# A change to a kernel

A Trainium2 kernel in raw Bass. Each change is traced through the code before it is run; then its result is given, and at the end why.

## The inputs

From the reference program:

~~~python
kernel_name = 'mk_seq_preln_d1_jaxref_r4_a3904e'
_drawn_inputs = setup_inputs
def setup_inputs(seed: int=0):
    np.random.seed(seed)
    _w = jnp.asarray
    def _L0_attn_setup():
        import jax, jax.numpy as jnp
        from jax import lax
        import numpy as np
        B, S, D = (4, 512, 256)
        D_INNER, D_STATE, D_CONV = (512, 16, 4)
        def silu(v):
            return v * jax.nn.sigmoid(v)
        key = jax.random.key(seed)
        ks = jax.random.split(key, 7)
        return {'x': jax.random.normal(ks[0], (B, S, D), jnp.float32), 'w_in': jax.random.normal(ks[1], (D, 2 * D_INNER), jnp.float32) * 0.02, 'conv_w': jax.random.normal(ks[2], (D_INNER, 1, D_CONV), jnp.float32) * 0.1, 'conv_b': jax.random.normal(ks[3], (D_INNER,), jnp.float32) * 0.01, 'w_B': jax.random.normal(ks[4], (D_INNER, D_STATE), jnp.float32) * 0.02, 'w_C': jax.random.normal(ks[5], (D_STATE, D_INNER), jnp.float32) * 0.02, 'w_out': jax.random.normal(ks[6], (D_INNER, D), jnp.float32) * 0.02}
    _L0_attn_in = _L0_attn_setup()
    def _L0_ffn_setup():
        import jax, jax.numpy as jnp
        import numpy as np
        TOP_K = 2
        key = jax.random.key(seed)
        ks = jax.random.split(key, 6)
        B, S, D, E = (8, 1024, 256, 8)
        s = 1.0 / np.sqrt(D)
        return {'x': jax.random.normal(ks[0], (B, S, D), dtype=jnp.float32), 'Wr': jax.random.normal(ks[1], (D, E), dtype=jnp.float32) * s, 'br': jnp.zeros((E,), dtype=jnp.float32), 'W1': jax.random.normal(ks[2], (E, D, D), dtype=jnp.float32) * s, 'b1': jnp.zeros((E, D), dtype=jnp.float32), 'W2': jax.random.normal(ks[3], (E, D, D), dtype=jnp.float32) * s, 'b2': jnp.zeros((E, D), dtype=jnp.float32)}
    _L0_ffn_in = _L0_ffn_setup()
    _d = {'L0_attn_x': _L0_attn_in['x'], 'L0_attn_w_in': _L0_attn_in['w_in'], 'L0_attn_conv_w': _L0_attn_in['conv_w'], 'L0_attn_conv_b': _L0_attn_in['conv_b'], 'L0_attn_w_B': _L0_attn_in['w_B'], 'L0_attn_w_C': _L0_attn_in['w_C'], 'L0_attn_w_out': _L0_attn_in['w_out'], 'L0_ffn_Wr': _L0_ffn_in['Wr'], 'L0_ffn_br': _L0_ffn_in['br'], 'L0_ffn_W1': _L0_ffn_in['W1'], 'L0_ffn_b1': _L0_ffn_in['b1'], 'L0_ffn_W2': _L0_ffn_in['W2'], 'L0_ffn_b2': _L0_ffn_in['b2']}
    _x0 = _d['L0_attn_x']
    _d['L0_attn_x'] = jax.random.normal(jax.random.fold_in(jax.random.key(seed), 1), (8, 1024, 256), dtype=_x0.dtype)
    del _x0
    return _d
def setup_inputs(seed=0):
    import zlib
    import numpy as np
    out = dict(_drawn_inputs(seed))
    spreads = {'L0_ffn_br': (0.0, 0.1), 'L0_ffn_b1': (0.0, 0.8), 'L0_ffn_b2': (0.0, 2.0)}
    factors = {'L0_attn_w_in': 8.0,
     'L0_attn_conv_w': 8.0,
     'L0_attn_conv_b': 8.0,
     'L0_attn_w_B': 8.0,
     'L0_attn_w_C': 8.0,
     'L0_attn_w_out': 8.0,
     'L0_ffn_Wr': 3.65,
     'L0_ffn_W1': 3.131,
     'L0_ffn_W2': 2.772}
    for name, (base, spread) in spreads.items():
        noise = np.random.default_rng([zlib.crc32(name.encode()), seed]).standard_normal(out[name].shape)
        drawn = base * np.exp(spread * noise) if base else spread * noise
        out[name] = jnp.asarray(drawn.astype(out[name].dtype))
    for name, factor in factors.items():
        out[name] = (out[name] * factor).astype(out[name].dtype)
    return out
~~~

## The kernel

This version passes the check below. Parts that the changes do not touch are left out, as marked.

~~~python
from contextlib import ExitStack
import concourse.bass as bass
from concourse import mybir
ALU = mybir.AluOpType
ACT = mybir.ActivationFunctionType
F32 = mybir.dt.float32
F32R = mybir.dt.float32r
U32 = mybir.dt.uint32
P = 128
DECAY, GAIN = 0.9, 0.1
EPS = 1e-5
TOP_K = 2
def build_block(nc, x, w_in, conv_w, conv_b, w_B, w_C, w_out, Wr, br, W1, b1, W2, b2, out):
    B, S, D = x.shape
    DI = w_out.shape[0]
    NST = w_B.shape[1]
    TAPS = conv_w.shape[2]
    E = Wr.shape[1]
    CH = 512
    PER = S // CH
    NC = B * PER
    TT = CH // P
    KD = D // P
    JD = DI // P
    JF = TOP_K * KD
    HALO = TAPS - 1
    REP = P // (2 * NST)
    assert PER == 2 and TT == 4 and KD == 2 and JD == 4 and JF == 4 and NST == 16 and E == 8
    x_t = x.rearrange("b s d -> (b s) d").rearrange("(c n p) d -> c p n d", p=P, n=TT)
    out_t = out.rearrange("b s d -> (b s) d").rearrange("(c n p) d -> c p n d", p=P, n=TT)
    with ExitStack() as ctx:
        def sb(name, shape, dt=F32):
            return ctx.enter_context(nc.sbuf_tensor(name, shape, dt))
        def sem(name):
            return ctx.enter_context(nc.semaphore(name))
        ident = sb("ident", [P, P])
        decay = sb("decay", [P, CH])
        w_in_hi, w_in_lo = sb("w_in_hi", [P, KD, 2 * DI], F32R), sb("w_in_lo", [P, KD, 2 * DI], F32R)
        w_out_hi, w_out_lo = sb("w_out_hi", [P, JD, D], F32R), sb("w_out_lo", [P, JD, D], F32R)
        b_mix = sb("b_mix", [P, JD, P], F32R)
        c_mix = sb("c_mix", [P, DI], F32R)
        wb_raw = sb("wb_raw", [P, JD, NST])
        tap_w = sb("tap_w", [P, JD, TAPS])
        tap_b = sb("tap_b", [P, JD])
        w_router = sb("w_router", [P, KD, E])
        b_router = sb("b_router", [1, E])
        w1_all, w2_all = sb("w1_all", [P, E, KD * D]), sb("w2_all", [P, E, KD * D])
        b1_all = sb("b1_all", [P, E, KD])
        b2_all = sb("b2_all", [P, E, D])
        w1_hi, w1_lo = sb("w1_hi", [P, TOP_K, KD * D], F32R), sb("w1_lo", [P, TOP_K, KD * D], F32R)
        w2_hi, w2_lo = sb("w2_hi", [P, TOP_K, KD * D], F32R), sb("w2_lo", [P, TOP_K, KD * D], F32R)
        b1_sel = sb("b1_sel", [P, TOP_K, KD])
        b2_sel = sb("b2_sel", [P, D])
        scores = sb("scores", [1, E])
        best = sb("best", [1, 8])
        expert = sb("expert", [1, 8], U32)
        x_in = sb("x_in", [P, TT, D])
        x_mid = sb("x_mid", [P, 2, TT, D])
        normed = sb("normed", [P, TT, D])
# ... lines 60 to 69 left out
        conv = sb("conv", [P, JD, CH + HALO])
        xc_hi, xc_lo = sb("xc_hi", [P, JD, CH], F32R), sb("xc_lo", [P, JD, CH], F32R)
        gate = sb("gate", [P, JD, CH])
        y_hi, y_lo = sb("y_hi", [P, JD, CH], F32R), sb("y_lo", [P, JD, CH], F32R)
        state = sb("state", [P, 2, CH])
        state_mix = sb("state_mix", [P, CH], F32R)
        hid = sb("hid", [P, JF, CH])
        hid_hi, hid_lo = sb("hid_hi", [P, JF, CH], F32R), sb("hid_lo", [P, JF, CH], F32R)
        turn = [ctx.enter_context(nc.psum_tensor(f"turn{k}", [P, CH], F32)) for k in range(KD)]
        tok = [ctx.enter_context(nc.psum_tensor(f"tok{h}", [P, CH], F32)) for h in range(2)]
        blk = [ctx.enter_context(nc.psum_tensor(f"blk{j}", [P, CH], F32)) for j in range(JD)]
        w_loaded = sem("w_loaded")
        win_loaded = sem("win_loaded")
        e_loaded = sem("e_loaded")
        x_loaded = sem("x_loaded")
        res_loaded = [sem("res_loaded0"), sem("res_loaded1")]
        consts_set = sem("consts_set")
        w_hi_set = sem("w_hi_set")
        w_lo_set = sem("w_lo_set")
        stat1_step, stat2_step = sem("stat1_step"), sem("stat2_step")
        stats1_ready = sem("stats1_ready")
        stats2_ready = sem("stats2_ready")
        rstd1_set, rstd2_set = sem("rstd1_set"), sem("rstd2_set")
        norm1_ready = sem("norm1_ready")
        norm2_ready = sem("norm2_ready")
        turned1, turned2 = sem("turned1"), sem("turned2")
# ... lines 96 to 111 left out
        mixed = sem("mixed")
        mid_set = sem("mid_set")
        b2_added = sem("b2_added")
        first_set = sem("first_set")
        scored = sem("scored")
        route_step = sem("route_step")
        halved = sem("halved")
        w1_hi_set, w1_lo_set = sem("w1_hi_set"), sem("w1_lo_set")
        w2_hi_set, w2_lo_set = sem("w2_hi_set"), sem("w2_lo_set")
        b1_set = sem("b1_set")
        b2_set = sem("b2_set")
        up_ready = sem("up_ready")
        gelu_set = sem("gelu_set")
        g_hi = sem("g_hi")
        g_lo = sem("g_lo")
        down_ready = sem("down_ready")
        done = sem("done")
        stored = [sem("stored0"), sem("stored1")]
        passed = sem("passed")
        NW = 7 + P // NST
        raw_in, raw_out, raw_c = gate[:], hid[:, 0:JD * D // CH, :], conv[:, 0, 0:DI]
        block = ctx.enter_context(nc.Block())
        def steps(eng, prologue, step, epilogue):
            prologue()
            with eng.Fori(0, NC // 2 - 1) as i:
                step(i * 2, 0, i, True)
                step(i * 2 + 1, 1, i, True)
            step(NC - 2, 0, NC // 2 - 1, False)
            epilogue()
        @block.sync
        def _(sp):
            sp.dma_start(x_in[:], x_t[0]).then_inc(x_loaded, 16)
            sp.dma_start(raw_in.rearrange("p j c -> p (j c)").rearrange("p (k c) -> p k c", k=KD),
                         w_in.rearrange("(k p) c -> p k c", p=P)).then_inc(win_loaded, 16)
            sp.dma_start(tap_w[:], conv_w.rearrange("(j p) o t -> p j (o t)", p=P)).then_inc(w_loaded, 16)
            with nc.allow_non_contiguous_dma(reason="small transposed loads, once"):
                sp.dma_start(tap_b[:], conv_b.rearrange("(j p) -> p j", p=P)).then_inc(w_loaded, 16)
                sp.dma_start(b1_all[:], b1.rearrange("e (k p) -> p e k", p=P)).then_inc(w_loaded, 16)
            sp.dma_start(wb_raw[:], w_B.rearrange("(j p) s -> p j s", p=P)).then_inc(w_loaded, 16)
            for r in range(P // NST):
                sp.dma_start(raw_c[r * NST:(r + 1) * NST, :], w_C).then_inc(w_loaded, 16)
            sp.dma_start(raw_out.rearrange("p h c -> p (h c)").rearrange("p (j c) -> p j c", j=JD),
                         w_out.rearrange("(j p) c -> p j c", p=P)).then_inc(win_loaded, 16)
            sp.dma_start(x_mid[:, 0], x_t[0]).then_inc(res_loaded[0], 16)
            sp.wait_ge(norm1_ready, 1)
            sp.dma_start(x_in[:], x_t[1]).then_inc(x_loaded, 16)
            sp.dma_start(w_router[:], Wr.rearrange("(k p) e -> p k e", p=P)).then_inc(w_loaded, 16)
            sp.dma_start(b_router[:], br.rearrange("(o e) -> o e", o=1)).then_inc(w_loaded, 16)
            sp.dma_start(w1_all[:].rearrange("p e (k d) -> p e k d", k=KD),
                         W1.rearrange("e (k p) d -> p e k d", p=P)).then_inc(e_loaded, 16)
            sp.dma_start(w2_all[:].rearrange("p e (k d) -> p e k d", k=KD),
                         W2.rearrange("e (k p) d -> p e k d", p=P)).then_inc(e_loaded, 16)
            sp.dma_start(b2_all[:], b2.rearrange("(o e) d -> o e d", o=1).broadcast_to([P, E, D])).then_inc(w_loaded, 16)
            sp.dma_start(x_mid[:, 1], x_t[1]).then_inc(res_loaded[1], 16)
            def fetch(c):
                sp.wait_ge(norm1_ready, c)
                sp.dma_start(x_in[:], x_t[c]).then_inc(x_loaded, 16)
            def store(f, q):
                sp.wait_ge(done, f * 2 + 4)
                sp.dma_start(out_t[f], x_mid[:, q]).then_inc(stored[q], 16)
            def refill(c, q, seq):
                sp.wait_ge(stored[q], seq * 16)
                sp.dma_start(x_mid[:, q], x_t[c]).then_inc(res_loaded[q], 16)
            def step(f, q, seq, ahead):
                if ahead:
                    fetch(f + 3)
                store(f, q)
                refill(f + 2, q, seq + 1)
            fetch(2)
            with sp.Fori(0, NC // 2 - 2) as i:
                step(i * 2, 0, i, True)
                step(i * 2 + 1, 1, i, True)
            step(NC - 4, 0, NC // 2 - 2, True)
            step(NC - 3, 1, NC // 2 - 2, False)
            store(NC - 2, 0)
            store(NC - 1, 1)
            for q in range(2):
                sp.wait_ge(stored[q], 16 * (NC // 2))
        @block.gpsimd
        def _(pool):
            nc.gpsimd.memset(minus_half[:], -0.5).then_inc(consts_set, 1)
            nc.gpsimd.memset(ident[:], 0.0).then_inc(consts_set, 1)
            nc.gpsimd.memset(decay[:], DECAY).then_inc(consts_set, 1)
            pool.wait_ge(consts_set, 3)
            nc.gpsimd.affine_select(out=ident[:], in_=ident[:], compare_op=ALU.not_equal, fill=1.0, base=0,
                                    pattern=[[-1, P]], channel_multiplier=1).then_inc(consts_set, 1)
            pool.wait_ge(consts_set, 4)
            def pow1(c):
                pool.wait_ge(stats1_ready, c + 1)
                nc.gpsimd.tensor_tensor(rstd1[:], var_eps1[:], minus_half[:], ALU.pow).then_inc(rstd1_set, 1)
            def norm1(c):
                pool.wait_ge(rstd1_set, c + 1)
                pool.sem_inc(passed, 1)
                for n in range(TT):
                    ins = nc.gpsimd.tensor_scalar(normed[:, n, :], x_in[:, n, :], neg_mean[:, n:n + 1],
                                                  rstd1[:, n:n + 1], ALU.add, ALU.mult)
                ins.then_inc(norm1_ready, 1)
            def pow2(f, h):
                pool.wait_ge(stats2_ready, f * 2 + h + 1)
                n = slice(2 * h, 2 * h + 2)
                nc.gpsimd.tensor_tensor(rstd2[:, n], var_eps2[:, n], minus_half[:, n], ALU.pow).then_inc(rstd2_set, 1)
            def split_conv(a, js):
                for j in js:
                    pool.wait_ge(xc_hi_set, a * JD + j + 1)
                    nc.gpsimd.tensor_tensor(xc_lo[:, j, :], conv[:, j, 0:CH], xc_hi[:, j, :].bitcast(F32),
                                            ALU.subtract).then_inc(xc_lo_set, 1)
            def choose(seq):
                pool.wait_ge(halved, 1)
                pool.wait_ge(route_step, seq * 3 + 3)
                pool.sem_inc(passed, 1)
                chosen = [nc.gpsimd.value_load(expert[0:1, t:t + 1], min_val=0, max_val=E - 1) for t in range(TOP_K)]
                for t in range(TOP_K):
                    raw = w2_all[:, bass.ds(chosen[t], 1), :].rearrange("p o c -> p (o c)")
                    nc.gpsimd.tensor_copy(w2_hi[:, t, :], raw).then_inc(w2_hi_set, 1)
                    pool.wait_ge(w2_hi_set, seq * TOP_K + t + 1)
                    pool.sem_inc(passed, 1)
                    nc.gpsimd.tensor_tensor(w2_lo[:, t, :], raw, w2_hi[:, t, :].bitcast(F32),
                                            ALU.subtract).then_inc(w2_lo_set, 1)
                rows = [b2_all[:, bass.ds(e, 1), :].rearrange("p o d -> p (o d)") for e in chosen]
                nc.gpsimd.tensor_tensor(b2_sel[:], rows[0], rows[1], ALU.add).then_inc(b2_set, 1)
            def split_y(a):
                for j in range(JD):
                    pool.wait_ge(y_hi_set, a * JD + j + 1)
                    nc.gpsimd.tensor_tensor(y_lo[:, j, :], gate[:, j, :], y_hi[:, j, :].bitcast(F32),
                                            ALU.subtract).then_inc(y_lo_set, 1)
            def add_b2(f, q, seq):
                if q == 0:
                    pool.wait_ge(b2_set, seq + 1)
                pool.wait_ge(norm2_ready, f * 2 + 2)
                for n in range(TT):
                    ins = nc.gpsimd.tensor_tensor(x_mid[:, q, n, :], x_mid[:, q, n, :], b2_sel[:], ALU.add)
                ins.then_inc(b2_added, 1)
            def prologue():
                pow1(0)
                norm1(0)
                pow1(1)
                pool.wait_ge(turned1, KD)
                norm1(1)
                split_conv(0, range(JD))
                pool.wait_ge(e_loaded, 32)
                pool.wait_ge(w_loaded, 16 * NW)
                for e in range(E):
                    nc.gpsimd.tensor_scalar(w2_all[:, e, :], w2_all[:, e, :], 1.0 / TOP_K, None, ALU.mult)
                    ins = nc.gpsimd.tensor_scalar(b2_all[:, e, :], b2_all[:, e, :], 1.0 / TOP_K, None, ALU.mult)
                ins.then_inc(halved, 1)
                split_y(0)
            def step(f, q, seq, more):
                a = f + 1
                split_conv(a, (0, 1))
                pow2(f, 0)
                split_conv(a, (2,))
                pow2(f, 1)
                split_conv(a, (3,))
                if q == 0:
                    choose(seq)
                if q == 1:
                    add_b2(f, q, seq)
                if more:
                    pow1(a + 1)
                    pool.wait_ge(turned2, f * KD + KD)
                    norm1(a + 1)
                if q == 0:
                    add_b2(f, q, seq)
                split_y(a)
            def epilogue():
                f = NC - 1
                pow2(f, 0)
                pow2(f, 1)
                add_b2(f, 1, None)
            steps(pool, prologue, step, epilogue)
        @block.scalar
        def _(act):
            def hi(dst, src, scale=1.0):
                return nc.scalar.activation(dst, src, ACT.Copy, scale=scale)
            act.wait_ge(win_loaded, 32)
            hi(w_in_hi[:].rearrange("p k c -> p (k c)"), raw_in.rearrange("p j c -> p (j c)")).then_inc(w_hi_set, 1)
            hi(w_out_hi[:].rearrange("p k c -> p (k c)"), raw_out.rearrange("p h c -> p (h c)")).then_inc(w_hi_set, 1)
            act.wait_ge(w_loaded, 16 * NW)
            nc.scalar.activation(state[:, 0, :], raw_c, ACT.Copy, scale=GAIN).then_inc(w_hi_set, 1)
            act.wait_ge(w_hi_set, 3)
            hi(c_mix[:], state[:, 0, :]).then_inc(w_hi_set, 1)
            for r in range(REP):
                hi(b_mix[:, :, 2 * r * NST:(2 * r + 1) * NST], wb_raw[:]).then_inc(w_hi_set, 1)
            def turn1_hi(c):
                for k in range(KD):
                    act.wait_ge(turned1, c * KD + k + 1)
                    hi(xn1_hi[:, k, :], turn[k][:]).then_inc(t1_hi, 1)
            def turn2_hi(f):
                for k in range(KD):
                    act.wait_ge(turned2, f * KD + k + 1)
                    hi(xn2_hi[:, k, :], turn[k][:]).then_inc(t2_hi, 1)
            def first_token(seq):
                act.wait_ge(turned_first, seq + 1)
                for k in range(KD):
                    hi(first_tok[:, k:k + 1], turn[k][:, 0:1]).then_inc(first_set, 1)
            def first_taps(a):
                act.wait_ge(edge_set, a + 1)
                for j in range(JD):
                    act.wait_ge(xp_ready, a * JD + j + 1)
                    nc.scalar.activation(conv[:, j, HALO:HALO + CH], blk[j][:], ACT.Identity, bias=tap_b[:, j:j + 1],
                                         scale=tap_w[:, j, 0:1]).then_inc(tap_first, 1)
            def silu(a, j):
                act.wait_ge(tap_added, a * JD * HALO + (j // 2) * 2 * HALO + 2 * (HALO - 1) + j % 2 + 1)
                nc.scalar.activation(conv[:, j, 0:CH], conv[:, j, 0:CH], ACT.Silu).then_inc(silu_set, 1)
            def silu_hi(a, j):
                act.wait_ge(silu_set, a * JD + j + 1)
                hi(xc_hi[:, j, :], conv[:, j, 0:CH]).then_inc(xc_hi_set, 1)
            def gates(a, j):
                act.wait_ge(z_ready, a * JD + j + 1)
                nc.scalar.activation(gate[:, j, :], blk[j][:], ACT.Silu).then_inc(gate_set, 1)
            def warm(func):
                nc.scalar.activation(unused[:], minus_half[0:1, 0:1], func)
            def choose_w1(e, t):
                hi(w1_hi[:, t, :], w1_all[:, bass.ds(e, 1), :].rearrange("p o c -> p (o c)")).then_inc(w1_hi_set, 1)
            def gelus(f):
                for j in range(JF + 1):
                    if j < JF:
                        act.wait_ge(up_ready, f * JF + j + 1)
                        nc.scalar.activation(hid[:, j, :], blk[j][:], ACT.Gelu,
                                             bias=b1_sel[:, j // KD, j % KD:j % KD + 1]).then_inc(gelu_set, 1)
                    if j > 0:
                        act.wait_ge(gelu_set, f * JF + j)
                        hi(hid_hi[:, j - 1, :], hid[:, j - 1, :]).then_inc(g_hi, 1)
            def state_hi(a, qa):
                act.wait_ge(scanned, a + 1)
                hi(state_mix[:], state[:, qa, :]).then_inc(h_hi, 1)
            def y_his(a):
                for j in range(JD):
                    act.wait_ge(y_set, a * JD + j + 1)
                    hi(y_hi[:, j, :], gate[:, j, :]).then_inc(y_hi_set, 1)
            def prologue():
                turn1_hi(0)
                act.wait_ge(consts_set, 1)
                act.wait_ge(w_lo_set, 4 + REP)
                first_taps(0)
                for j in range(JD):
                    silu(0, j)
                    silu_hi(0, j)
                for j in range(JD):
                    gates(0, j)
                state_hi(0, 0)
                turn1_hi(1)
                y_his(0)
            def step(f, q, seq, more):
                a, qa = f + 1, 1 - q
                first_taps(a)
                silu(a, 0)
                silu(a, 1)
                silu_hi(a, 0)
                silu_hi(a, 1)
                gates(a, 0)
                silu(a, 2)
                silu(a, 3)
                silu_hi(a, 2)
                if q == 0:
                    first_token(seq)
                silu_hi(a, 3)
                gates(a, 1)
                gates(a, 2)
                if q == 0:
                    act.wait_ge(e_loaded, 32)
                    act.wait_ge(route_step, seq * 3 + 3)
                    act.sem_inc(passed, 1)
                    chosen = [nc.scalar.value_load(expert[0:1, t:t + 1], min_val=0, max_val=E - 1) for t in range(TOP_K)]
                    choose_w1(chosen[0], 0)
                gates(a, 3)
                turn2_hi(f)
                if q == 0:
                    choose_w1(chosen[1], 1)
                warm(ACT.Gelu)
                state_hi(a, qa)
                if q == 0:
                    act.wait_ge(b1_set, seq + 1)
                gelus(f)
                y_his(a)
                if more:
                    turn1_hi(a + 1)
                warm(ACT.Silu)
            def epilogue():
                turn2_hi(NC - 1)
                gelus(NC - 1)
            steps(act, prologue, step, epilogue)
        @block.vector
        def _(dve):
            def lo(dst, src, hi):
                return nc.vector.tensor_tensor(dst, src, hi.bitcast(F32), ALU.subtract)
            dve.sem_inc(done, 2)
            def stats1(c):
                dve.wait_ge(x_loaded, c * 16 + 16)
                for n in range(TT):
                    ins = nc.vector.bn_stats(stats1_t[:, n, :], x_in[:, n, :])
                ins.then_inc(stat1_step, 1)
                if not (isinstance(c, int) and c == 0):
                    dve.wait_ge(norm1_ready, c)
                dve.wait_ge(stat1_step, c * 2 + 1)
                dve.sem_inc(passed, 1)
                for n in range(TT):
                    ins = nc.vector.bn_aggr(mean_var1[:, n, :], stats1_t[:, n, :])
                ins.then_inc(stat1_step, 1)
                dve.wait_ge(stat1_step, c * 2 + 2)
                nc.vector.tensor_scalar(neg_mean[:], mean_var1[:, :, 0], -1.0, None, ALU.mult)
                nc.vector.tensor_scalar(var_eps1[:], mean_var1[:, :, 1], EPS, None, ALU.add).then_inc(stats1_ready, 1)
            def residual(f, q, seq, h):
                if h == 0:
                    dve.wait_ge(res_loaded[q], seq * 16 + 16)
                dve.wait_ge(mixed, f * 2 + h + 1)
                rows = x_mid[:, q, 2 * h:2 * h + 2, :].rearrange("p n d -> p (n d)")
                nc.vector.tensor_tensor(rows, tok[h][:], rows, ALU.add).then_inc(mid_set, 1)
# ... lines 420 to 437 left out
            def norm2(f, q, h):
                dve.wait_ge(rstd2_set, f * 2 + h + 1)
                for n in (2 * h, 2 * h + 1):
                    ins = nc.vector.tensor_scalar(normed[:, n, :], x_mid[:, q, n, :], mean_var2[:, n, 0:1],
                                                  rstd2[:, n:n + 1], ALU.subtract, ALU.mult)
                ins.then_inc(norm2_ready, 1)
            def turn1_lo(c):
                for k in range(KD):
                    dve.wait_ge(t1_hi, c * KD + k + 1)
                    lo(xn1_lo[:, k, :], turn[k][:], xn1_hi[:, k, :]).then_inc(t1_lo, 1)
            def turn2_lo(f):
                for k in range(KD):
                    dve.wait_ge(t2_hi, f * KD + k + 1)
                    lo(xn2_lo[:, k, :], turn[k][:], xn2_hi[:, k, :]).then_inc(t2_lo, 1)
            def tap(a, j, t):
                if t == 1:
                    dve.wait_ge(tap_first, a * JD + j + 1)
                else:
                    dve.wait_ge(tap_added, a * JD * HALO + j // 2 * 2 * HALO + (t - 2) * 2 + j % 2 + 1)
                cols = conv[:, j, HALO - t:HALO - t + CH]
                nc.vector.scalar_tensor_tensor(cols, blk[j][:], tap_w[:, j, t:t + 1], cols, ALU.mult,
                                               ALU.add).then_inc(tap_added, 1)
            def taps(a, pair):
                for t in range(1, TAPS):
                    tap(a, 2 * pair, t)
                    tap(a, 2 * pair + 1, t)
            def hidden_lo(f):
                for j in range(JF):
                    dve.wait_ge(g_hi, f * JF + j + 1)
                    lo(hid_lo[:, j, :], hid[:, j, :], hid_hi[:, j, :]).then_inc(g_lo, 1)
            def edge(c, opens):
                if opens:
                    src = tap_b[:].rearrange("p (j o) -> p j o", o=1).broadcast_to([P, JD, HALO])
                else:
                    src = conv[:, :, CH:CH + HALO]
                if not (isinstance(c, int) and c == 0):
                    dve.wait_ge(xc_lo_set, c * JD)
                nc.vector.tensor_copy(conv[:, :, 0:HALO], src).then_inc(edge_set, 1)
            def scan(a, qa):
                dve.wait_ge(u_ready, a + 1)
                start = 0.0 if qa == 0 else state[:, 0, CH - 1:CH]
                nc.vector.tensor_tensor_scan(state[:, qa, :], decay[:], tok[1][:], start, ALU.mult,
                                             ALU.add).then_inc(scanned, 1)
            def state_lo(a, qa):
                dve.wait_ge(h_hi, a + 1)
                lo(state_mix[P // 2:P, :], state[P // 2:P, qa, :], state_mix[P // 2:P, :]).then_inc(h_lo, 1)
            def ys(a):
                for j in range(JD):
                    dve.wait_ge(c_ready, a * JD + j + 1)
                    nc.vector.tensor_tensor(gate[:, j, :], blk[j][:], gate[:, j, :], ALU.mult).then_inc(y_set, 1)
            def finish(f, q, h):
                dve.wait_ge(down_ready, f * 2 + h + 1)
                dve.wait_ge(b2_added, f + 1)
                rows = x_mid[:, q, 2 * h:2 * h + 2, :].rearrange("p n d -> p (n d)")
                nc.vector.tensor_tensor(rows, tok[h][:], rows, ALU.add).then_inc(done, 1)
            def route(seq):
                dve.wait_ge(scored, seq + 1)
                nc.vector.tensor_tensor(scores[:], tok[0][0:1, 0:E], b_router[:], ALU.add).then_inc(route_step, 1)
                dve.wait_ge(route_step, seq * 3 + 1)
                dve.sem_inc(passed, 1)
                nc.vector.max(best[:], scores[:]).then_inc(route_step, 1)
                dve.wait_ge(route_step, seq * 3 + 2)
                dve.sem_inc(passed, 1)
                nc.vector.max_index(expert[:], best[:], scores[:]).then_inc(route_step, 1)
            def read_choice(seq):
                dve.wait_ge(e_loaded, 32)
                dve.wait_ge(route_step, seq * 3 + 3)
                dve.sem_inc(passed, 1)
                return [nc.vector.value_load(expert[0:1, t:t + 1], min_val=0, max_val=E - 1) for t in range(TOP_K)]
            def choose_w1(seq, chosen, t):
                dve.wait_ge(w1_hi_set, seq * TOP_K + t + 1)
                lo(w1_lo[:, t, :], w1_all[:, bass.ds(chosen[t], 1), :].rearrange("p o c -> p (o c)"),
                   w1_hi[:, t, :]).then_inc(w1_lo_set, 1)
            def choose_b1(seq, chosen):
                for t, e in enumerate(chosen):
                    ins = nc.vector.tensor_copy(b1_sel[:, t, :], b1_all[:, bass.ds(e, 1), :].rearrange("p o k -> p (o k)"))
                ins.then_inc(b1_set, 1)
            def prologue():
                stats1(0)
                dve.wait_ge(w_hi_set, 1)
                lo(w_in_lo[:].rearrange("p k c -> p (k c)"), raw_in.rearrange("p j c -> p (j c)"),
                   w_in_hi[:].rearrange("p k c -> p (k c)")).then_inc(w_lo_set, 1)
                turn1_lo(0)
                dve.wait_ge(w_hi_set, 2)
                lo(w_out_lo[:].rearrange("p k c -> p (k c)"), raw_out.rearrange("p h c -> p (h c)"),
                   w_out_hi[:].rearrange("p k c -> p (k c)")).then_inc(w_lo_set, 1)
                dve.wait_ge(w_hi_set, 4 + REP)
                for r in range(REP):
                    lo(b_mix[:, :, (2 * r + 1) * NST:(2 * r + 2) * NST], wb_raw[:],
                       b_mix[:, :, 2 * r * NST:(2 * r + 1) * NST]).then_inc(w_lo_set, 1)
                for r in (P // 4, 3 * P // 4):
                    rows = slice(r, r + P // 4)
                    lo(c_mix[rows, :], state[rows, 0, :], c_mix[rows, :]).then_inc(w_lo_set, 1)
                edge(0, True)
                stats1(1)
                taps(0, 0)
                taps(0, 1)
                edge(1, False)
                dve.wait_ge(consts_set, 4)
                scan(0, 0)
                state_lo(0, 0)
                turn1_lo(1)
                ys(0)
            def step(f, q, seq, more):
                a, qa = f + 1, 1 - q
                taps(a, 0)
                tap(a, 2, 1)
                tap(a, 3, 1)
                residual(f, q, seq, 0)
                tap(a, 2, 2)
                stats2(f, q, 0, (lambda: tap(a, 3, 2), lambda: tap(a, 2, 3)))
                tap(a, 3, 3)
                norm2(f, q, 0)
                residual(f, q, seq, 1)
                stats2(f, q, 1)
                if q == 0:
                    route(seq)
                norm2(f, q, 1)
                if q == 0:
                    chosen = read_choice(seq)
                if q == 0:
                    choose_w1(seq, chosen, 0)
                turn2_lo(f)
                scan(a, qa)
                if q == 0:
                    choose_w1(seq, chosen, 1)
                    choose_b1(seq, chosen)
                state_lo(a, qa)
                if more:
                    edge(a + 1, qa == 1)
                    stats1(a + 1)
                hidden_lo(f)
                ys(a)
                finish(f, q, 0)
                if more:
                    turn1_lo(a + 1)
                finish(f, q, 1)
# ... lines 575 to 587 left out
        def _(pe):
            mm = nc.tensor.matmul
            def turns(tiles, sem_out):
                for k in range(KD):
                    for t in tiles:
                        ins = nc.tensor.transpose(turn[k][:, t * P:(t + 1) * P], normed[:, t, k * P:(k + 1) * P],
                                                  ident[:])
                    if sem_out is not None:
                        ins.then_inc(sem_out, 1)
                return ins
            def turns1(c):
                pe.wait_ge(norm1_ready, c + 1)
                turns(range(TT), turned1)
# ... lines 601 to 612 left out
            def in_proj(a, j, part, sem_out):
                cols = slice(part * DI + j * P, part * DI + (j + 1) * P)
                project(j, lambda k: w_in_hi[:, k, cols], lambda k: w_in_lo[:, k, cols],
                        lambda k: xn1_hi[:, k, :], lambda k: xn1_lo[:, k, :],
                        (t1_hi, t1_lo) if part == 0 and j == 0 else None, a, sem_out)
            def xp(a):
                for j in range(JD):
                    if not (isinstance(a, int) and a == 0):
                        pe.wait_ge(y_set, a * JD - JD + j + 1)
                    in_proj(a, j, 0, xp_ready)
            def z(a, j):
                pe.wait_ge(tap_added, a * JD * HALO + (j // 2) * 2 * HALO + 2 * (HALO - 1) + j % 2 + 1)
                in_proj(a, j, 1, z_ready)
# ... lines 626 to 636 left out
            def tokens(h, j, last, his, los, whi, wlo):
                for n in range(2):
                    rows = slice((2 * h + n) * P, (2 * h + n + 1) * P)
                    dst = tok[h][:, n * D:(n + 1) * D]
                    mm(dst, his[:, j, rows], whi, start=(j == 0 and n == 0), stop=False, skip_group_check=True)
                    mm(dst, his[:, j, rows], wlo, start=False, stop=False, skip_group_check=True)
                    ins = mm(dst, los[:, j, rows], whi, start=False, stop=(last and n == 1), skip_group_check=True)
                return ins
            def down(f, h, js=range(JF)):
                for j in js:
                    if h == 0:
                        pe.wait_ge(g_lo, f * JF + j + 1)
                    t, cols = j // KD, slice(j % KD * D, (j % KD + 1) * D)
                    ins = tokens(h, j, j == JF - 1, hid_hi, hid_lo, w2_hi[:, t, cols], w2_lo[:, t, cols])
                if js[-1] == JF - 1:
                    ins.then_inc(down_ready, 1)
            def out_proj(f, h):
                pe.wait_ge(done, f * 2 + h + 1)
                for j in range(JD):
                    if h == 0:
                        pe.wait_ge(y_lo_set, f * JD + j + 1)
                    ins = tokens(h, j, j == JD - 1, y_hi, y_lo, w_out_hi[:, j, :], w_out_lo[:, j, :])
                ins.then_inc(mixed, 1)
            def state_in_hi(a):
                for j in range(JD):
                    pe.wait_ge(xc_hi_set, a * JD + j + 1)
                    mm(tok[1][:], b_mix[:, j, :], xc_hi[:, j, :], start=(j == 0), stop=False)
            def state_in_lo(a):
                for j in range(JD):
                    pe.wait_ge(xc_lo_set, a * JD + j + 1)
                    ins = mm(tok[1][:], b_mix[:, j, :], xc_lo[:, j, :], start=False, stop=(j == JD - 1))
                ins.then_inc(u_ready, 1)
            def state_out(a, js):
                pe.wait_ge(h_lo, a + 1)
                for j in js:
                    if not (isinstance(a, int) and a == 0):
                        pe.wait_ge(gelu_set, (a - 1) * JF + j + 1)
                    mm(blk[j][:], c_mix[:, j * P:(j + 1) * P], state_mix[:], start=True,
                       stop=True).then_inc(c_ready, 1)
            def prologue():
                pe.wait_ge(consts_set, 4)
                turns1(0)
                pe.wait_ge(w_lo_set, 1)
                xp(0)
                for j in range(JD):
                    z(0, j)
                pe.wait_ge(w_lo_set, 4 + REP)
                state_in_hi(0)
                state_in_lo(0)
                turns1(1)
                pe.wait_ge(gate_set, JD)
                state_out(0, range(JD))
            def step(f, q, seq, more):
                a = f + 1
                xp(a)
                out_proj(f, 0)
                out_proj(f, 1)
                z(a, 0)
                z(a, 1)
                if q == 1:
                    z(a, 2)
                pe.wait_ge(norm2_ready, f * 2 + 1)
                ins = turns(range(2), None)
                if q == 0:
                    ins.then_inc(turned_first, 1)
                    z(a, 2)
                    pe.wait_ge(first_set, seq * KD + KD)
                    for k in range(KD):
                        ins = mm(tok[0][0:1, 0:E], first_tok[:, k:k + 1], w_router[:, k, :], start=(k == 0),
                                 stop=(k == KD - 1))
                    ins.then_inc(scored, 1)
                z(a, 3)
                pe.wait_ge(mid_set, f * 2 + 2)
                state_in_hi(a)
                pe.wait_ge(norm2_ready, f * 2 + 2)
                turns(range(2, TT), turned2)
                state_in_lo(a)
                up(f, q, seq)
                state_out(a, range(JD - 1))
                if q == 0:
                    pe.wait_ge(w2_lo_set, seq * TOP_K + TOP_K)
                down(f, 0, (0,))
                state_out(a, (JD - 1,))
                down(f, 0, range(1, JF))
                if more:
                    turns1(a + 1)
                down(f, 1)
# ... lines 724 to 734 left out
_INS = ["L0_attn_x", "L0_attn_w_in", "L0_attn_conv_w", "L0_attn_conv_b", "L0_attn_w_B", "L0_attn_w_C",
        "L0_attn_w_out", "L0_ffn_Wr", "L0_ffn_br", "L0_ffn_W1", "L0_ffn_b1", "L0_ffn_W2", "L0_ffn_b2"]
def kernel(**inputs):
# ... lines 738 to 743 left out
    for name in _INS:
        a = _np.ascontiguousarray(inputs[name])
        arrays[f"in_{name}"] = a
        args.append(nc.dram_tensor(f"in_{name}", a.shape, _mybir.dt.from_np(a.dtype), kind="ExternalInput").ap())
    shape = inputs["L0_attn_x"].shape
    args.append(nc.dram_tensor("out_0", shape, F32, kind="ExternalOutput").ap())
# ... lines 750 to 753 left out
~~~

## The check

Each version is built for the chip and then run in the instruction-level simulator with its race detector on. The run must end, and the outputs must be finite and agree with the reference within bounds. A version can fail by a data race, a semaphore race, a deadlock, NaN or inf, wrong values, a read of memory that it has not written, or a refusal by the build. The simulator fills memory that was never written with NaN and refuses most reads of bytes that still belong to an earlier tile.

## Change 1, to the kernel above

~~~diff
--- before.py
+++ after.py
@@ -50,7 +50,7 @@
         w1_hi, w1_lo = sb("w1_hi", [P, TOP_K, KD * D], F32R), sb("w1_lo", [P, TOP_K, KD * D], F32R)
         w2_hi, w2_lo = sb("w2_hi", [P, TOP_K, KD * D], F32R), sb("w2_lo", [P, TOP_K, KD * D], F32R)
         b1_sel = sb("b1_sel", [P, TOP_K, KD])
-        b2_sel = sb("b2_sel", [P, D])
+        b2_sum, b2_sel = sb("b2_sum", [P, D]), sb("b2_sel", [P, D])
         scores = sb("scores", [1, E])
         best = sb("best", [1, 8])
         expert = sb("expert", [1, 8], U32)
@@ -78,14 +78,18 @@
         turn = [ctx.enter_context(nc.psum_tensor(f"turn{k}", [P, CH], F32)) for k in range(KD)]
         tok = [ctx.enter_context(nc.psum_tensor(f"tok{h}", [P, CH], F32)) for h in range(2)]
         blk = [ctx.enter_context(nc.psum_tensor(f"blk{j}", [P, CH], F32)) for j in range(JD)]
-        w_loaded = sem("w_loaded")
         win_loaded = sem("win_loaded")
+        wout_loaded = sem("wout_loaded")
+        taps_loaded = sem("taps_loaded")
+        mix_loaded = sem("mix_loaded")
+        late_loaded = sem("late_loaded")
         e_loaded = sem("e_loaded")
         x_loaded = sem("x_loaded")
         res_loaded = [sem("res_loaded0"), sem("res_loaded1")]
         consts_set = sem("consts_set")
         w_hi_set = sem("w_hi_set")
         w_lo_set = sem("w_lo_set")
+        z_out_lo_set = sem("z_out_lo_set")
         stat1_step, stat2_step = sem("stat1_step"), sem("stat2_step")
         stats1_ready = sem("stats1_ready")
         stats2_ready = sem("stats2_ready")
@@ -115,7 +119,6 @@
         first_set = sem("first_set")
         scored = sem("scored")
         route_step = sem("route_step")
-        halved = sem("halved")
         w1_hi_set, w1_lo_set = sem("w1_hi_set"), sem("w1_lo_set")
         w2_hi_set, w2_lo_set = sem("w2_hi_set"), sem("w2_lo_set")
         b1_set = sem("b1_set")
@@ -128,8 +131,9 @@
         done = sem("done")
         stored = [sem("stored0"), sem("stored1")]
         passed = sem("passed")
-        NW = 7 + P // NST
-        raw_in, raw_out, raw_c = gate[:], hid[:, 0:JD * D // CH, :], conv[:, 0, 0:DI]
+        raw_in = gate[:].rearrange("p j c -> p (j c)").rearrange("p (k c) -> p k c", k=KD)
+        raw_out = hid[:, 0:JD * D // CH, :].rearrange("p h c -> p (h c)").rearrange("p (j c) -> p j c", j=JD)
+        raw_c = hid[:, JF - 1, :]
         block = ctx.enter_context(nc.Block())
         def steps(eng, prologue, step, epilogue):
             prologue()
@@ -141,28 +145,23 @@
         @block.sync
         def _(sp):
             sp.dma_start(x_in[:], x_t[0]).then_inc(x_loaded, 16)
-            sp.dma_start(raw_in.rearrange("p j c -> p (j c)").rearrange("p (k c) -> p k c", k=KD),
-                         w_in.rearrange("(k p) c -> p k c", p=P)).then_inc(win_loaded, 16)
-            sp.dma_start(tap_w[:], conv_w.rearrange("(j p) o t -> p j (o t)", p=P)).then_inc(w_loaded, 16)
-            with nc.allow_non_contiguous_dma(reason="small transposed loads, once"):
-                sp.dma_start(tap_b[:], conv_b.rearrange("(j p) -> p j", p=P)).then_inc(w_loaded, 16)
-                sp.dma_start(b1_all[:], b1.rearrange("e (k p) -> p e k", p=P)).then_inc(w_loaded, 16)
-            sp.dma_start(wb_raw[:], w_B.rearrange("(j p) s -> p j s", p=P)).then_inc(w_loaded, 16)
-            for r in range(P // NST):
-                sp.dma_start(raw_c[r * NST:(r + 1) * NST, :], w_C).then_inc(w_loaded, 16)
-            sp.dma_start(raw_out.rearrange("p h c -> p (h c)").rearrange("p (j c) -> p j c", j=JD),
-                         w_out.rearrange("(j p) c -> p j c", p=P)).then_inc(win_loaded, 16)
-            sp.dma_start(x_mid[:, 0], x_t[0]).then_inc(res_loaded[0], 16)
+            for part in range(2):
+                cols = slice(part * DI, (part + 1) * DI)
+                sp.dma_start(raw_in[:, :, cols], w_in[:, cols].rearrange("(k p) c -> p k c", p=P)).then_inc(win_loaded, 16)
+            sp.dma_start(raw_out, w_out.rearrange("(j p) c -> p j c", p=P)).then_inc(wout_loaded, 16)
             sp.wait_ge(norm1_ready, 1)
             sp.dma_start(x_in[:], x_t[1]).then_inc(x_loaded, 16)
-            sp.dma_start(w_router[:], Wr.rearrange("(k p) e -> p k e", p=P)).then_inc(w_loaded, 16)
-            sp.dma_start(b_router[:], br.rearrange("(o e) -> o e", o=1)).then_inc(w_loaded, 16)
+            sp.dma_start(x_mid[:, 0], x_t[0]).then_inc(res_loaded[0], 16)
+            sp.dma_start(x_mid[:, 1], x_t[1]).then_inc(res_loaded[1], 16)
+            sp.dma_start(w_router[:], Wr.rearrange("(k p) e -> p k e", p=P)).then_inc(late_loaded, 16)
+            sp.dma_start(b_router[:], br.rearrange("(o e) -> o e", o=1)).then_inc(late_loaded, 16)
+            with nc.allow_non_contiguous_dma(reason="a small transposed load, once"):
+                sp.dma_start(b1_all[:], b1.rearrange("e (k p) -> p e k", p=P)).then_inc(late_loaded, 16)
             sp.dma_start(w1_all[:].rearrange("p e (k d) -> p e k d", k=KD),
                          W1.rearrange("e (k p) d -> p e k d", p=P)).then_inc(e_loaded, 16)
             sp.dma_start(w2_all[:].rearrange("p e (k d) -> p e k d", k=KD),
                          W2.rearrange("e (k p) d -> p e k d", p=P)).then_inc(e_loaded, 16)
-            sp.dma_start(b2_all[:], b2.rearrange("(o e) d -> o e d", o=1).broadcast_to([P, E, D])).then_inc(w_loaded, 16)
-            sp.dma_start(x_mid[:, 1], x_t[1]).then_inc(res_loaded[1], 16)
+            sp.dma_start(b2_all[:], b2.rearrange("(o e) d -> o e d", o=1).broadcast_to([P, E, D])).then_inc(e_loaded, 16)
             def fetch(c):
                 sp.wait_ge(norm1_ready, c)
                 sp.dma_start(x_in[:], x_t[c]).then_inc(x_loaded, 16)
@@ -216,7 +215,7 @@
                     nc.gpsimd.tensor_tensor(xc_lo[:, j, :], conv[:, j, 0:CH], xc_hi[:, j, :].bitcast(F32),
                                             ALU.subtract).then_inc(xc_lo_set, 1)
             def choose(seq):
-                pool.wait_ge(halved, 1)
+                pool.wait_ge(e_loaded, 48)
                 pool.wait_ge(route_step, seq * 3 + 3)
                 pool.sem_inc(passed, 1)
                 chosen = [nc.gpsimd.value_load(expert[0:1, t:t + 1], min_val=0, max_val=E - 1) for t in range(TOP_K)]
@@ -228,7 +227,10 @@
                     nc.gpsimd.tensor_tensor(w2_lo[:, t, :], raw, w2_hi[:, t, :].bitcast(F32),
                                             ALU.subtract).then_inc(w2_lo_set, 1)
                 rows = [b2_all[:, bass.ds(e, 1), :].rearrange("p o d -> p (o d)") for e in chosen]
-                nc.gpsimd.tensor_tensor(b2_sel[:], rows[0], rows[1], ALU.add).then_inc(b2_set, 1)
+                nc.gpsimd.tensor_tensor(b2_sum[:], rows[0], rows[1], ALU.add).then_inc(b2_set, 1)
+                pool.wait_ge(b2_set, seq * 2 + 1)
+                pool.sem_inc(passed, 1)
+                nc.gpsimd.tensor_scalar(b2_sel[:], b2_sum[:], 1.0 / TOP_K, None, ALU.mult).then_inc(b2_set, 1)
             def split_y(a):
                 for j in range(JD):
                     pool.wait_ge(y_hi_set, a * JD + j + 1)
@@ -236,24 +238,24 @@
                                             ALU.subtract).then_inc(y_lo_set, 1)
             def add_b2(f, q, seq):
                 if q == 0:
-                    pool.wait_ge(b2_set, seq + 1)
+                    pool.wait_ge(b2_set, seq * 2 + 2)
                 pool.wait_ge(norm2_ready, f * 2 + 2)
                 for n in range(TT):
                     ins = nc.gpsimd.tensor_tensor(x_mid[:, q, n, :], x_mid[:, q, n, :], b2_sel[:], ALU.add)
                 ins.then_inc(b2_added, 1)
             def prologue():
+                def weights_lo(dst, src, his):
+                    nc.gpsimd.tensor_tensor(dst, src, his.bitcast(F32), ALU.subtract).then_inc(z_out_lo_set, 1)
                 pow1(0)
                 norm1(0)
+                pool.wait_ge(w_hi_set, 2)
+                weights_lo(w_in_lo[:, :, DI:], raw_in[:, :, DI:], w_in_hi[:, :, DI:])
                 pow1(1)
                 pool.wait_ge(turned1, KD)
                 norm1(1)
+                pool.wait_ge(w_hi_set, 3)
+                weights_lo(w_out_lo[:], raw_out, w_out_hi[:])
                 split_conv(0, range(JD))
-                pool.wait_ge(e_loaded, 32)
-                pool.wait_ge(w_loaded, 16 * NW)
-                for e in range(E):
-                    nc.gpsimd.tensor_scalar(w2_all[:, e, :], w2_all[:, e, :], 1.0 / TOP_K, None, ALU.mult)
-                    ins = nc.gpsimd.tensor_scalar(b2_all[:, e, :], b2_all[:, e, :], 1.0 / TOP_K, None, ALU.mult)
-                ins.then_inc(halved, 1)
                 split_y(0)
             def step(f, q, seq, more):
                 a = f + 1
@@ -283,15 +285,25 @@
         def _(act):
             def hi(dst, src, scale=1.0):
                 return nc.scalar.activation(dst, src, ACT.Copy, scale=scale)
-            act.wait_ge(win_loaded, 32)
-            hi(w_in_hi[:].rearrange("p k c -> p (k c)"), raw_in.rearrange("p j c -> p (j c)")).then_inc(w_hi_set, 1)
-            hi(w_out_hi[:].rearrange("p k c -> p (k c)"), raw_out.rearrange("p h c -> p (h c)")).then_inc(w_hi_set, 1)
-            act.wait_ge(w_loaded, 16 * NW)
-            nc.scalar.activation(state[:, 0, :], raw_c, ACT.Copy, scale=GAIN).then_inc(w_hi_set, 1)
-            act.wait_ge(w_hi_set, 3)
-            hi(c_mix[:], state[:, 0, :]).then_inc(w_hi_set, 1)
-            for r in range(REP):
-                hi(b_mix[:, :, 2 * r * NST:(2 * r + 1) * NST], wb_raw[:]).then_inc(w_hi_set, 1)
+            act.dma_start(tap_w[:], conv_w.rearrange("(j p) o t -> p j (o t)", p=P)).then_inc(taps_loaded, 16)
+            with nc.allow_non_contiguous_dma(reason="a small transposed load, once"):
+                act.dma_start(tap_b[:], conv_b.rearrange("(j p) -> p j", p=P)).then_inc(taps_loaded, 16)
+            act.dma_start(wb_raw[:], w_B.rearrange("(j p) s -> p j s", p=P)).then_inc(mix_loaded, 16)
+            for r in range(P // NST):
+                act.dma_start(raw_c[r * NST:(r + 1) * NST, :], w_C).then_inc(mix_loaded, 16)
+            for part in range(2):
+                act.wait_ge(win_loaded, 16 * part + 16)
+                cols = slice(part * DI, (part + 1) * DI)
+                hi(w_in_hi[:, :, cols], raw_in[:, :, cols]).then_inc(w_hi_set, 1)
+            def other_weights_hi():
+                act.wait_ge(wout_loaded, 16)
+                hi(w_out_hi[:], raw_out).then_inc(w_hi_set, 1)
+                act.wait_ge(mix_loaded, 16 * (1 + P // NST))
+                hi(state[:, 0, :], raw_c, GAIN).then_inc(w_hi_set, 1)
+                for r in range(REP):
+                    hi(b_mix[:, :, 2 * r * NST:(2 * r + 1) * NST], wb_raw[:]).then_inc(w_hi_set, 1)
+                act.wait_ge(w_hi_set, 4 + REP)
+                hi(c_mix[:], state[:, 0, :]).then_inc(w_hi_set, 1)
             def turn1_hi(c):
                 for k in range(KD):
                     act.wait_ge(turned1, c * KD + k + 1)
@@ -342,11 +354,15 @@
             def prologue():
                 turn1_hi(0)
                 act.wait_ge(consts_set, 1)
-                act.wait_ge(w_lo_set, 4 + REP)
+                act.wait_ge(taps_loaded, 32)
                 first_taps(0)
+                warm(ACT.Silu)
+                other_weights_hi()
                 for j in range(JD):
                     silu(0, j)
                     silu_hi(0, j)
+                act.wait_ge(w_lo_set, 1)
+                act.wait_ge(z_out_lo_set, 1)
                 for j in range(JD):
                     gates(0, j)
                 state_hi(0, 0)
@@ -369,7 +385,7 @@
                 gates(a, 1)
                 gates(a, 2)
                 if q == 0:
-                    act.wait_ge(e_loaded, 32)
+                    act.wait_ge(e_loaded, 48)
                     act.wait_ge(route_step, seq * 3 + 3)
                     act.sem_inc(passed, 1)
                     chosen = [nc.scalar.value_load(expert[0:1, t:t + 1], min_val=0, max_val=E - 1) for t in range(TOP_K)]
@@ -489,8 +505,9 @@
                 dve.wait_ge(down_ready, f * 2 + h + 1)
                 dve.wait_ge(b2_added, f + 1)
                 rows = x_mid[:, q, 2 * h:2 * h + 2, :].rearrange("p n d -> p (n d)")
-                nc.vector.tensor_tensor(rows, tok[h][:], rows, ALU.add).then_inc(done, 1)
+                nc.vector.scalar_tensor_tensor(rows, tok[h][:], 1.0 / TOP_K, rows, ALU.mult, ALU.add).then_inc(done, 1)
             def route(seq):
+                dve.wait_ge(late_loaded, 48)
                 dve.wait_ge(scored, seq + 1)
                 nc.vector.tensor_tensor(scores[:], tok[0][0:1, 0:E], b_router[:], ALU.add).then_inc(route_step, 1)
                 dve.wait_ge(route_step, seq * 3 + 1)
@@ -500,7 +517,7 @@
                 dve.sem_inc(passed, 1)
                 nc.vector.max_index(expert[:], best[:], scores[:]).then_inc(route_step, 1)
             def read_choice(seq):
-                dve.wait_ge(e_loaded, 32)
+                dve.wait_ge(e_loaded, 48)
                 dve.wait_ge(route_step, seq * 3 + 3)
                 dve.sem_inc(passed, 1)
                 return [nc.vector.value_load(expert[0:1, t:t + 1], min_val=0, max_val=E - 1) for t in range(TOP_K)]
@@ -515,23 +532,20 @@
             def prologue():
                 stats1(0)
                 dve.wait_ge(w_hi_set, 1)
-                lo(w_in_lo[:].rearrange("p k c -> p (k c)"), raw_in.rearrange("p j c -> p (j c)"),
-                   w_in_hi[:].rearrange("p k c -> p (k c)")).then_inc(w_lo_set, 1)
+                lo(w_in_lo[:, :, 0:DI], raw_in[:, :, 0:DI], w_in_hi[:, :, 0:DI]).then_inc(w_lo_set, 1)
                 turn1_lo(0)
-                dve.wait_ge(w_hi_set, 2)
-                lo(w_out_lo[:].rearrange("p k c -> p (k c)"), raw_out.rearrange("p h c -> p (h c)"),
-                   w_out_hi[:].rearrange("p k c -> p (k c)")).then_inc(w_lo_set, 1)
-                dve.wait_ge(w_hi_set, 4 + REP)
+                dve.wait_ge(taps_loaded, 32)
+                edge(0, True)
+                taps(0, 0)
+                stats1(1)
+                taps(0, 1)
+                dve.wait_ge(w_hi_set, 5 + REP)
                 for r in range(REP):
                     lo(b_mix[:, :, (2 * r + 1) * NST:(2 * r + 2) * NST], wb_raw[:],
                        b_mix[:, :, 2 * r * NST:(2 * r + 1) * NST]).then_inc(w_lo_set, 1)
                 for r in (P // 4, 3 * P // 4):
                     rows = slice(r, r + P // 4)
                     lo(c_mix[rows, :], state[rows, 0, :], c_mix[rows, :]).then_inc(w_lo_set, 1)
-                edge(0, True)
-                stats1(1)
-                taps(0, 0)
-                taps(0, 1)
                 edge(1, False)
                 dve.wait_ge(consts_set, 4)
                 scan(0, 0)
@@ -678,9 +692,12 @@
                 turns1(0)
                 pe.wait_ge(w_lo_set, 1)
                 xp(0)
+                pe.wait_ge(z_out_lo_set, 1)
                 for j in range(JD):
                     z(0, j)
-                pe.wait_ge(w_lo_set, 4 + REP)
+                pe.wait_ge(w_lo_set, 3 + REP)
+                pe.wait_ge(z_out_lo_set, 2)
+                pe.wait_ge(late_loaded, 48)
                 state_in_hi(0)
                 state_in_lo(0)
                 turns1(1)
~~~

### Trace

1. Hunks in order.
 - SBUF: adds `b2_sum` [P, D].
 - Semaphores: `w_loaded` and `halved` go; `wout_loaded`, `taps_loaded`, `mix_loaded`, `late_loaded`, `z_out_lo_set` come.
 - Views: `raw_in` and `raw_out` become 3-D; `raw_c` moves from `conv[:, 0, 0:DI]` to `hid[:, JF - 1, :]`.
 - SP: `w_in` arrives by two DMAs on `win_loaded`; `w_out` has its own semaphore; `x_mid` loads move; `Wr`, `br`, `b1` go to `late_loaded`; `b2` goes to `e_loaded`.
 - Pool: `choose` waits `e_loaded` 48 and adds a two-step b2; `add_b2` waits `seq * 2 + 2`; the prologue drops the halving and computes the low z part and the low `w_out`.
 - ACT: issues the tap and mix loads; splits `w_in` per part; `other_weights_hi` moves after `first_taps(0)`.
 - DVE: `finish` scales `tok` by 1/2; `route` waits `late_loaded`; prologue reordered.
 - PE: prologue waits change.

2. Counts of `w_hi_set`, with REP = 128/32 = 4. The `w_in` parts give 1 and 2, `w_out` gives 3, `state` gives 4, four `b_mix` copies give 8, `c_mix` gives 9. ACT waits 4 + REP = 8 before reading `state` for `c_mix`. DVE waits 5 + REP = 9. Pool waits 2 and 3. All increments come from ACT, a strict FIFO, so each value names one instruction.

3. Counts of `w_lo_set`: 1 for the x part, 5 after `b_mix`, 7 after `c_mix`; PE waits 3 + REP = 7. `z_out_lo_set` reaches 1 and 2, both from Pool. These agree.

4. Is the old content of `gate` overwritten early? `raw_in` is read by ACT, DVE and Pool. ACT waits `w_lo_set` 1 and `z_out_lo_set` 1 before `gates(0, 0)`, which covers both other readers.

5. `hid` holds `raw_out` in rows 0 and 1 (JD*D/CH = 2) and `raw_c` in row 3, so they are disjoint. The first gelu waits `up_ready`; PE reaches `up` only past `z_out_lo_set` 2, which follows Pool's read of `raw_out`. `raw_c` is read by ACT, whose own `w_hi_set` 8 wait follows. `conv` no longer holds a raw load, so `edge(0, True)` may write it without the old full weight wait; it needs `tap_b`, covered by `taps_loaded` 32.

6. `state[:, 0, :]` is overwritten by `scan(0, 0)`. DVE itself reads it last for `c_mix`, and `u_ready` requires PE past `w_lo_set` 7, which those reads increment. Closed.

7. Can the prologue hang? DVE: `stats1(0)`, low x part, `turn1_lo(0)`, `edge`, `taps(0, 0)`. PE runs `xp(0)` with `w_lo_set` 1 and the turned values; ACT runs `first_taps(0)` after `edge_set` 1. DVE then does `stats1(1)`, needing `x_loaded` 32, which SP issues after `norm1_ready` 1. Pool has passed `w_hi_set` 2 and waits for `stats1_ready` 2 in `pow1(1)`. `taps(0, 1)` needs only ACT's first taps. `other_weights_hi` waits on DMAs alone, so Pool gets 3 and DVE gets 9. PE's z wait is met before `pow1(1)`. No cycle shows.

8. Full-count load waits. `taps_loaded` has two DMAs and is waited at 32. `mix_loaded` has 1 + 8 = 9 DMAs, waited at 144. `late_loaded` has three, at 48. `e_loaded` has three, at 48. `wout_loaded` has one, at 16. In each the wait takes the whole sum, so finishing order does not matter.

9. `win_loaded` differs. SP runs `for part in range(2)` and issues `raw_in[:, :, cols]` twice, each `.then_inc(win_loaded, 16)`, with nothing between the two. ACT runs `act.wait_ge(win_loaded, 16 * part + 16)`: 16 for part 0, 32 for part 1. Does 16 mean that part 0 has landed? Each DMA spans 128 partitions, so 16 engines each post +1. The Trainium skill's DMA page states that completion is not FIFO per issuing engine, and that two in-flight DMAs sharing one semaphore can let the lower wait pass on the later one's increments. For example, 15 increments from part 0 and one from part 1 make 16 while eight partitions of part 0 are still missing.

10. Does another line order the two? ACT's own DMAs use other semaphores. SP's first later wait is `sp.wait_ge(norm1_ready, 1)`, after both DMAs are issued. Nothing makes part 1's issue follow ACT's wait at 16. So `hi(w_in_hi[:, :, 0:DI], raw_in[:, :, 0:DI])` reads `gate` behind a wait that different increments can meet.

11. Compare `x_loaded`: the load of `x_t[1]` is issued after `norm1_ready` 1, which itself follows the wait for 16, so one load is in flight. `res_loaded` and `stored` are split by q with a wait between uses. Those stay sound; the new `win_loaded` wait is the only intermediate count over concurrent DMAs.

12. Arithmetic. `w2_all` is no longer halved; `finish` computes tok/2 + rows, and b2 is (b2a + b2b)/2. `b2_set` gains 2 per choice: wait `seq * 2 + 1` before the scaling, `seq * 2 + 2` in `add_b2`. For seq 0 these are 1 and 2, for seq 1 they are 3 and 4, and for the last, seq 3, 7 and 8. Values hold. `scalar_tensor_tensor` takes one PSUM tensor input, which is legal.

13. Late loads: PE waits `late_loaded` 48 before any router matmul; `route` waits it before `b_router`, and `choose_b1` follows `route` on DVE. `b2_all` is covered by `e_loaded` 48 in `choose`.

14. Operands: GpSimd touches only SBUF in the new subtracts; shapes are [P, 2, 512] and [P, 4, 256] on both sides. Memory grows 1 KiB; a rough sum of the printed tensors, with the four left-out `xn` buffers taken at 4 KiB each, is about 199 KiB, under the roughly 208 usable. The omitted lines (project, stats2, epilogue, kernel) decide nothing here.

15. Weighing: counts, reuse of raw buffers and arithmetic close. The one fault is the wait for 16 on `win_loaded` with two DMAs in flight. It comes at ACT's first compute instruction, before anything else could fail, and the detector is expected to report it as a semaphore race whatever the data. A data race on `gate` is its consequence, ranked second. The remaining doubt is whether the detector takes DMAs of one queue as finishing in order.

Verdict before the run: it fails with a semaphore race (chance of passing: 10 in 100).

### Result

The version failed with a semaphore race.

~~~text
SemaphoreRace: Activation (I-477) waits for semaphore $100 win_loaded >= 16, which can be met by SP (I-53) (incremented it to 16) and also by SP (I-54) (incremented it to 32): on hardware the wait may pass after either.
~~~

## Trying a fix

Step 9 found this. I-477 is ACT's wait `16 * part + 16` at part 0; I-53 and I-54 are SP's two `w_in` loads, taking `win_loaded` to 16 and 32. Each load needs its own semaphore. Steps 8 and 11 clear the other load waits.

~~~diff
--- before.py
+++ after.py
@@ -79,5 +79,5 @@
         tok = [ctx.enter_context(nc.psum_tensor(f"tok{h}", [P, CH], F32)) for h in range(2)]
         blk = [ctx.enter_context(nc.psum_tensor(f"blk{j}", [P, CH], F32)) for j in range(JD)]
-        win_loaded = sem("win_loaded")
+        win_loaded = [sem("win_loaded0"), sem("win_loaded1")]
         wout_loaded = sem("wout_loaded")
         taps_loaded = sem("taps_loaded")
@@ -148,5 +148,5 @@
             for part in range(2):
                 cols = slice(part * DI, (part + 1) * DI)
-                sp.dma_start(raw_in[:, :, cols], w_in[:, cols].rearrange("(k p) c -> p k c", p=P)).then_inc(win_loaded, 16)
+                sp.dma_start(raw_in[:, :, cols], w_in[:, cols].rearrange("(k p) c -> p k c", p=P)).then_inc(win_loaded[part], 16)
             sp.dma_start(raw_out, w_out.rearrange("(j p) c -> p j c", p=P)).then_inc(wout_loaded, 16)
             sp.wait_ge(norm1_ready, 1)
@@ -293,5 +293,5 @@
                 act.dma_start(raw_c[r * NST:(r + 1) * NST, :], w_C).then_inc(mix_loaded, 16)
             for part in range(2):
-                act.wait_ge(win_loaded, 16 * part + 16)
+                act.wait_ge(win_loaded[part], 16)
                 cols = slice(part * DI, (part + 1) * DI)
                 hi(w_in_hi[:, :, cols], raw_in[:, :, cols]).then_inc(w_hi_set, 1)
~~~

Each wait for 16 now takes the full count of the only DMA on its semaphore, so no other load can meet it, and ACT still splits part 0 before part 1 must land. The patch adds one semaphore and no SBUF bytes. `w_hi_set` counts are unchanged. The remaining risk is a second fault hidden behind the early stop, perhaps in the reordered prologue, though its counts and buffer reuse close on a recount. Chance of passing: 86 in 100.

The patched version passed the check.

The run confirms that the patched version passes the check; it was not run on a chip. The patch cures the fault: each of ACT's two waits takes the whole count of the one DMA on its semaphore. It adds no order between the two loads and keeps the split, so part 0 can still be converted while part 1 is in flight. It gives up one more semaphore and no part of the change.

## Why change 1 failed

The rule comes from the message: a wait must not be one that an increment it does not count can help to meet. The Trainium skill's DMA page gives the mechanism: each engine posts its share on its own, so a count below the full sum of the DMAs in flight names no single DMA. Before the change, `act.wait_ge(win_loaded, 32)` took the full sum.

A chip could read stale weights: the page reports stale partitions on trn2 from this same sharing of a semaphore. This kernel on a chip: not run.

The trace in hindsight. Steps 9 and 10 decided it, and both hold. Step 1 is false in "`raw_in` and `raw_out` become 3-D": `gate[:]` and `hid[:, 0:JD * D // CH, :]` were already 3-D, and the change only regroups their free dimensions. Step 12 is false in "for the last, seq 3, 7 and 8". NC = 8 * 2 = 16, and `step(NC - 2, 0, NC // 2 - 1, False)` makes the last seq 7, so `seq * 2 + 1` and `seq * 2 + 2` give 15 and 16. The scheme still holds. The result settles step 15's doubt: the detector does not take the two DMAs of SP as finishing in order. The second-ranked data race on `gate` is not named by the message, and the patched version removes it with the same wait. Step 7 is inexact in "waits on DMAs alone": `other_weights_hi` also runs `act.wait_ge(w_hi_set, 4 + REP)`, but ACT's own earlier instructions meet that wait, so its finding of no cycle stands.

To carry over. When one load is split into several DMAs so that a consumer can start on the first part, check every wait below the full sum: unless each later DMA is issued only after that wait has passed, or only after the DMAs that it counts have completed, each part needs its own semaphore.
